# Start-up rework of the decoder kernel: split constant and weight loads, reordered first-batch preparation, rope sum moved to the vector engine, and a later slot for the max transpose

A Trainium2 kernel in raw Bass, reviewed for correctness before it was run.

## The reference

~~~python
import numpy as np
import jax
import jax.numpy as jnp
def _softmax(x, axis=-1):
    return jax.nn.softmax(x, axis=axis)
def _gelu(x):
    return jax.nn.gelu(x, approximate=True)
def _silu(x):
    return jax.nn.silu(x)
def _sigmoid(x):
    return jax.nn.sigmoid(x)
def _layernorm(x, axis=-1, eps=1e-05):
    m = jnp.mean(x, axis=axis, keepdims=True)
    v = jnp.var(x, axis=axis, keepdims=True)
    return (x - m) / jnp.sqrt(v + eps)
def _scatter_add(tgt, idx, src, axis=0):
    return tgt.at[idx].add(src)
def _segment_sum(src, seg, n):
    return jax.ops.segment_sum(src, seg, n)
kernel_name = 'mk_decoder_preln_d1_seqx_r8_4fdcaf'
def setup_inputs(seed: int=0):
    np.random.seed(seed)
    _w = jnp.asarray
    def _rec_inputs():
        import jax
        import jax.numpy as jnp
        _rk = jax.random.key(seed)
        x = 7.22e-05 + 1 * jax.random.normal(jax.random.fold_in(_rk, 1), (4, 256, 128), jnp.float32)
        _lenS = 256 - jax.random.randint(jax.random.fold_in(_rk, 7), (4,), 0, max(1, 256 // 4) + 1, jnp.int32)
        _lenS2 = 1601 - jax.random.randint(jax.random.fold_in(_rk, 8), (4,), 0, max(1, 1601 // 4) + 1, jnp.int32)
        _ctx_1024P = jax.random.normal(jax.random.fold_in(_rk, 11), (4, 16, 128), jnp.float32)
        _ctx_1024c = jax.random.dirichlet(jax.random.fold_in(_rk, 511), 0.3 * jnp.ones((16,), jnp.float32), (4, 1601))
        _ctx_1024t = jnp.einsum('bsk,bkd->bsd', _ctx_1024c, _ctx_1024P)
        _ctx_1024t = _ctx_1024t * jax.lax.rsqrt(jnp.mean(jnp.square(_ctx_1024t)) + 1e-12) * 0.953939
        ctx_1024 = 4.13588e-05 + 0.999923 * (_ctx_1024t + 0.3 * jax.random.normal(jax.random.fold_in(_rk, 611), (4, 1601, 128), jnp.float32))
        return (x, ctx_1024)
    x, ctx_1024 = _rec_inputs()
    def _L0_attn_setup():
        import jax, jax.numpy as jnp
        import numpy as np
        HEAD_DIM = 64
        ROPE_BASE = 10000.0
        def _rope(y):
            B, H, T, hd = y.shape
            theta = jnp.exp(jnp.log(ROPE_BASE) * jnp.arange(hd // 2, dtype=jnp.float32) / hd)
            args = jnp.arange(T, dtype=jnp.float32)[:, None] * theta
            c, s = (jnp.cos(args), jnp.sin(args))
            y2 = y.reshape(B, H, T, hd // 2, 2)
            x0, x1 = (y2[..., 0], y2[..., 1])
            return jnp.stack([x0 * c - x1 * s, x0 * s + x1 * c], axis=-1).reshape(B, H, T, hd)
        key = jax.random.key(seed)
        ks = jax.random.split(key, 5)
        B, T, D = (2, 256, 128)
        scale = 1.0 / np.sqrt(D)
        return {'x': jax.random.normal(ks[0], (B, T, D), dtype=jnp.float32), 'wq': jax.random.normal(ks[1], (D, D), dtype=jnp.float32) * scale, 'wk': jax.random.normal(ks[2], (D, D), dtype=jnp.float32) * scale, 'wv': jax.random.normal(ks[3], (D, D), dtype=jnp.float32) * scale, 'wo': jax.random.normal(ks[4], (D, D), dtype=jnp.float32) * scale}
    _L0_attn_all = _L0_attn_setup()
    _L0_attn_in = {k: v for k, v in _L0_attn_all.items() if k in ('wq', 'wk', 'wv', 'wo')}
    del _L0_attn_all
    def _L0_xattn_setup():
        import jax, jax.numpy as jnp
        import numpy as np
        EMBED_DIM = 128
        NUM_HEADS = 16
        HEAD_DIM = EMBED_DIM // NUM_HEADS
        B, S = (4, 256)
        key = jax.random.key(seed)
        ks = jax.random.split(key, 11)
        sc = 1.0 / np.sqrt(EMBED_DIM)
        return {'query': jax.random.normal(ks[0], (B, S, EMBED_DIM), jnp.float32), 'key': jax.random.normal(ks[1], (B, S, EMBED_DIM), jnp.float32), 'value': jax.random.normal(ks[2], (B, S, EMBED_DIM), jnp.float32), 'Wq': jax.random.normal(ks[3], (EMBED_DIM, EMBED_DIM), jnp.float32) * sc, 'Wk': jax.random.normal(ks[4], (EMBED_DIM, EMBED_DIM), jnp.float32) * sc, 'Wv': jax.random.normal(ks[5], (EMBED_DIM, EMBED_DIM), jnp.float32) * sc, 'Wo': jax.random.normal(ks[6], (EMBED_DIM, EMBED_DIM), jnp.float32) * sc, 'bq': jax.random.normal(ks[7], (EMBED_DIM,), jnp.float32) * 0.01, 'bk': jax.random.normal(ks[8], (EMBED_DIM,), jnp.float32) * 0.01, 'bv': jax.random.normal(ks[9], (EMBED_DIM,), jnp.float32) * 0.01, 'bo': jax.random.normal(ks[10], (EMBED_DIM,), jnp.float32) * 0.01}
    _L0_xattn_all = _L0_xattn_setup()
    _L0_xattn_in = {k: v for k, v in _L0_xattn_all.items() if k in ('Wq', 'Wk', 'Wv', 'Wo', 'bq', 'bk', 'bv', 'bo')}
    del _L0_xattn_all
    def _L0_ffn_setup():
        import jax, jax.numpy as jnp
        import numpy as np
        LORA_DIM = 16
        LORA_TOKEN_INDEX = 1
        B, S, D, H = (4, 256, 128, 512)
        key = jax.random.key(seed)
        ks = jax.random.split(key, 6)
        x = jax.random.normal(ks[0], (B, S, D), dtype=jnp.float32)
        W1 = jax.random.normal(ks[1], (H, D), dtype=jnp.float32) * 0.02
        b1 = jnp.zeros((H,), dtype=jnp.float32)
        W2 = jax.random.normal(ks[2], (D, H), dtype=jnp.float32) * 0.02
        b2 = jnp.zeros((D,), dtype=jnp.float32)
        scale = jnp.asarray(0.001, dtype=jnp.float32)
        return {'x': x, 'W1': W1, 'b1': b1, 'W2': W2, 'b2': b2, 'scale': scale}
    _L0_ffn_all = _L0_ffn_setup()
    _L0_ffn_in = {k: v for k, v in _L0_ffn_all.items() if k in ('W1', 'b1', 'W2', 'b2', 'scale')}
    del _L0_ffn_all
    return {'x': x, 'ctx_1024': ctx_1024, 'L0_attn_wq': _L0_attn_in['wq'], 'L0_attn_wk': _L0_attn_in['wk'], 'L0_attn_wv': _L0_attn_in['wv'], 'L0_attn_wo': _L0_attn_in['wo'], 'L0_xattn_Wq': _L0_xattn_in['Wq'], 'L0_xattn_Wk': _L0_xattn_in['Wk'], 'L0_xattn_Wv': _L0_xattn_in['Wv'], 'L0_xattn_Wo': _L0_xattn_in['Wo'], 'L0_xattn_bq': _L0_xattn_in['bq'], 'L0_xattn_bk': _L0_xattn_in['bk'], 'L0_xattn_bv': _L0_xattn_in['bv'], 'L0_xattn_bo': _L0_xattn_in['bo'], 'L0_ffn_W1': _L0_ffn_in['W1'], 'L0_ffn_b1': _L0_ffn_in['b1'], 'L0_ffn_W2': _L0_ffn_in['W2'], 'L0_ffn_b2': _L0_ffn_in['b2'], 'L0_ffn_scale': _L0_ffn_in['scale']}
def reference(x, ctx_1024, L0_attn_wq, L0_attn_wk, L0_attn_wv, L0_attn_wo, L0_xattn_Wq, L0_xattn_Wk, L0_xattn_Wv, L0_xattn_Wo, L0_xattn_bq, L0_xattn_bk, L0_xattn_bv, L0_xattn_bo, L0_ffn_W1, L0_ffn_b1, L0_ffn_W2, L0_ffn_b2, L0_ffn_scale):
    import jax
    import jax.numpy as jnp
    def _L0_attn_ref(x, wq, wk, wv, wo):
        import jax, jax.numpy as jnp
        import numpy as np
        HEAD_DIM = 64
        ROPE_BASE = 10000.0
        def _rope(y):
            B, H, T, hd = y.shape
            theta = jnp.exp(jnp.log(ROPE_BASE) * jnp.arange(hd // 2, dtype=jnp.float32) / hd)
            args = jnp.arange(T, dtype=jnp.float32)[:, None] * theta
            c, s = (jnp.cos(args), jnp.sin(args))
            y2 = y.reshape(B, H, T, hd // 2, 2)
            x0, x1 = (y2[..., 0], y2[..., 1])
            return jnp.stack([x0 * c - x1 * s, x0 * s + x1 * c], axis=-1).reshape(B, H, T, hd)
        B, T, D = x.shape
        hd = HEAD_DIM
        H = D // hd
        qk_scale = hd ** (-0.25)
        def split_heads(y):
            return y.reshape(B, T, H, hd).transpose(0, 2, 1, 3)
        q = split_heads(x @ wq.T) * qk_scale
        k = split_heads(x @ wk.T) * qk_scale
        v = split_heads(x @ wv.T)
        q, k = (_rope(q), _rope(k))
        mask = jnp.where(jnp.tril(jnp.ones((T, T), dtype=bool)), 0.0, -jnp.inf).astype(x.dtype)
        energy = jnp.einsum('bhtd,bhld->bhtl', q, k) + mask
        attn = jax.nn.softmax(energy, axis=-1)
        out = jnp.einsum('bhtl,bhld->bhtd', attn, v)
        out = out.transpose(0, 2, 1, 3).reshape(B, T, D)
        return out @ wo.T
    def _L0_xattn_ref(query, key, value, Wq, Wk, Wv, Wo, bq, bk, bv, bo):
        import jax, jax.numpy as jnp
        import numpy as np
        EMBED_DIM = 128
        NUM_HEADS = 16
        HEAD_DIM = EMBED_DIM // NUM_HEADS
        B, S = (4, 256)
        def split_heads(x):
            Bx, Sx, _ = x.shape
            return x.reshape(Bx, Sx, NUM_HEADS, HEAD_DIM).transpose(0, 2, 1, 3)
        Q = split_heads(query @ Wq + bq)
        K = split_heads(key @ Wk + bk)
        V = split_heads(value @ Wv + bv)
        scale = 1.0 / np.sqrt(HEAD_DIM).astype(np.float32)
        scores = jnp.einsum('bhqd,bhkd->bhqk', Q, K) * scale
        attn = jax.nn.softmax(scores, axis=-1)
        ctx = jnp.einsum('bhqk,bhkd->bhqd', attn, V)
        ctx = ctx.transpose(0, 2, 1, 3).reshape(query.shape[0], query.shape[1], EMBED_DIM)
        return ctx @ Wo + bo
    def _L0_ffn_ref(x, W1, b1, W2, b2, scale):
        import jax, jax.numpy as jnp
        import numpy as np
        LORA_DIM = 16
        LORA_TOKEN_INDEX = 1
        B, S, D, H = (4, 256, 128, 512)
        Bx, Sx, Dx = x.shape
        Hx = W1.shape[0]
        lt = jax.lax.dynamic_slice_in_dim(x, LORA_TOKEN_INDEX, LORA_DIM, axis=1)
        even = lt[:, ::2, :]
        odd = lt[:, 1::2, :]
        m1 = (even[:, :4, :, None] * odd[:, :4, None, :]).reshape(Bx, Hx, Dx)
        m2 = (even[:, 4:, :, None] * odd[:, 4:, None, :]).reshape(Bx, Dx, Hx)
        h = jnp.einsum('bsd,hd->bsh', x, W1) + scale * jnp.einsum('bsd,bhd->bsh', x, m1) + b1
        h = jax.nn.gelu(h, approximate=False)
        out = jnp.einsum('bsh,oh->bso', h, W2) + scale * jnp.einsum('bsh,boh->bso', h, m2) + b2
        return out
    x = x + _L0_attn_ref(_layernorm(x, axis=-1), L0_attn_wq, L0_attn_wk, L0_attn_wv, L0_attn_wo)
    x = x + _L0_xattn_ref(_layernorm(x, axis=-1), ctx_1024, ctx_1024, L0_xattn_Wq, L0_xattn_Wk, L0_xattn_Wv, L0_xattn_Wo, L0_xattn_bq, L0_xattn_bk, L0_xattn_bv, L0_xattn_bo)
    x = x + _L0_ffn_ref(_layernorm(x, axis=-1), L0_ffn_W1, L0_ffn_b1, L0_ffn_W2, L0_ffn_b2, L0_ffn_scale)
    return x
_drawn_inputs = setup_inputs
def setup_inputs(seed=0):
    import zlib
    import numpy as np
    out = dict(_drawn_inputs(seed))
    spreads = {'L0_ffn_b1': (0.0, 0.371), 'L0_ffn_b2': (0.0, 0.1)}
    factors = {'L0_xattn_bq': 30.118, 'L0_xattn_bk': 64.0, 'L0_xattn_bv': 5.471, 'L0_xattn_bo': 5.771}
    for name, (base, spread) in spreads.items():
        noise = np.random.default_rng([zlib.crc32(name.encode()), seed]).standard_normal(out[name].shape)
        drawn = base * np.exp(spread * noise) if base else spread * noise
        out[name] = jnp.asarray(drawn.astype(out[name].dtype))
    for name, factor in factors.items():
        out[name] = (out[name] * factor).astype(out[name].dtype)
    return out
~~~

## The kernel before

This version passed the check below.

Parts that the change does not touch are left out, as marked.

~~~python
from contextlib import ExitStack
import numpy as np
import concourse.bass as bass
from concourse import mybir
ALU = mybir.AluOpType
ACT = mybir.ActivationFunctionType
AX = mybir.AxisListType
F32 = mybir.dt.float32
BF16 = mybir.dt.bfloat16
P = 128
B = 4
S = 256
QT = S // P
D = 128
L = 1601
HA, DA = 2, 64
HX, DX = 16, 8
HF = 512
FJ = HF // P
EPS = 1e-5
UB = 4
KT_FULL = L // P
LAST = L - KT_FULL * P
KT = KT_FULL + 1
STEPS = KT_FULL // 2 + 1
GU = 4 * (STEPS - 1) + 2
GB = UB * GU
EB = 3
PB = 13
KC = 4
CW = (L + 3) // KC
LP = KC * CW
MU = 4 * QT * KC
AHEAD = (0, 8, 8, 8)
NR = 4
K_PART = (0, 1, 2, 0, 1, 0)
Q_PART = (0, 0, 0, 1, 1, 2)
TERMS = len(K_PART)
RUNS = ((0, 3), (3, 5), (5, 6))
TR = TERMS * DX
PR = 2 * TR
VW = DX + 1
VQ = 4 * VW
TWO_ONES = float(np.array([0x3F803F80], np.uint32).view(np.float32)[0])
VPAD = KT * VQ + 32 - VW
W_COLS, C_COLS = {}, {}
def _columns(table, items):
    at = 0
    for name, width in items:
        table[name] = (at, at + width)
        at += width
    return at
W_N = _columns(W_COLS, [("wq", D), ("wqs", D), ("wk", D), ("wks", D), ("wv", D), ("wo", D),
                        ("Wq", D), ("Wk", D), ("Wv", D), ("Wo", D), ("W1", HF), ("W2", FJ * D),
                        ("bq", 1), ("bk", 1), ("bv", 1), ("b1", FJ), ("bo", D), ("b2", D), ("scale", 1)])
C_N = _columns(C_COLS, [("ident", P), ("cos", 2 * S), ("sin", 2 * S), ("mask", 3 * P), ("pow", 2 * B), ("eps", QT), ("zero", 1),
                        ("selT", 4 * 16 + 4), ("selE2", 16), ("selR", 16), ("rmask", P), ("bmask", P)])
def constants():
    c = np.zeros((P, C_N), np.float32)
    def put(name, v):
        a, b = C_COLS[name]
        c[:v.shape[0], a:b] = v.reshape(v.shape[0], b - a)
    put("ident", np.eye(P, dtype=np.float32))
    theta = np.exp(np.log(np.float32(10000.0)) * np.arange(DA // 2, dtype=np.float32) / np.float32(DA))
    angle = np.arange(S, dtype=np.float32)[None, :] * theta.astype(np.float32)[:, None]
    row = np.arange(P)
    scale = np.float32(DA ** -0.25)
    cos = np.cos(angle)[(row % DA) // 2] * scale
    sin = np.sin(angle)[(row % DA) // 2] * scale * np.where(row % 2, 1.0, -1.0)[:, None]
    put("cos", np.concatenate([cos, cos], 1).astype(np.float32))
    put("sin", np.concatenate([sin, sin], 1).astype(np.float32))
    causal = np.where(np.tril(np.ones((P, P), bool)), 0.0, -1e30).astype(np.float32)
    put("mask", np.concatenate([causal, np.zeros((P, P), np.float32), causal], 1))
    put("pow", np.full((P, 2 * B), -0.5, np.float32))
    put("eps", np.full((P, QT), EPS, np.float32))
# ... lines 76 to 94 left out
PREP_SIDE = {
# ... lines 96 to 100 left out
    (1, 5, "end"): ["pT0", "pT1"],
    (1, 6, "mid"): ["V2", "V3"], (1, 6, "end"): ["av"],
    (2, 0, "end"): ["aT", "store"],
    (2, 1, "mid"): ["wo"],
    (2, 2, "mid"): ["ln2"], (2, 2, "end"): ["x2T"],
    (2, 3, "end"): ["q"],
    (2, 4, "end"): ["load"],
}
POST_SIDE = {
    (0, 1, "end"): ["OT"],
    (0, 2, "mid"): ["Wo"],
    (0, 3, "mid"): ["ln3"], (0, 3, "end"): ["x3T"],
    (0, 4, "mid"): ["selE", "sel"], (0, 4, "end"): ["T"],
    (0, 5, "end"): ["h0", "h1"],
    (0, 6, "mid"): ["T2"], (0, 6, "end"): ["out"],
}
PREP_ALL = ["ln1", "xT", "K0", "K1", "qk", "qks", "v", "K2", "K3", "e0", "e1", "V0", "V1", "soft", "pT0", "pT1",
            "V2", "V3", "av", "aT", "store", "wo", "ln2", "x2T", "q", "load"]
POST_ALL = ["OT", "Wo", "ln3", "x3T", "selE", "sel", "T", "h0", "h1", "T2", "out"]
QUOTA = [[6, 6, 6, 4, 2, 4, 4], [6, 6, 5, 4, 3, 4, 4], [6, 6, 6, 4, 2, 0, 0], [2, 9, 9, 8, 4, 4, 4]]
def unit_plan(u, prev=True, nxt=True, nxt2=True, prep=True, post=True):
    plan = []
    k, k2 = AHEAD[(u + 1) % UB], 0
    def side(step, where):
        for name in (PREP_SIDE.get((u, step, where), []) if prep else []):
            plan.append(("prep", name))
        for name in (POST_SIDE.get((u, step, where), []) if post else []):
            plan.append(("post", name))
    for step in range(STEPS):
        todo = []
        for _ in range(QUOTA[u][step]):
            if k < MU:
                todo += [("M", "M", 1, k)] if nxt else []
                k += 1
            else:
                todo += [("M", "M", 2, k2)] if nxt2 else []
                k2 += 1
        if step == 5 and nxt:
            plan.append(("mT", "mT"))
        if step == 6 and nxt:
            todo.append(("rows",))
        for half in range(2 if step < STEPS - 1 else 1):
            plan.append(("S", step, half))
            plan += todo[:2]
            todo = todo[2:]
        if step == 1 and prev:
            plan.append(("norm", "norm"))
        side(step, "mid")
        if step:
            plan.append(("PV", step - 1))
        elif prev:
            plan.append(("PVlast",))
        plan += todo
        side(step, "end")
    assert not nxt or (k == MU and (not nxt2 or k2 == AHEAD[(u + 2) % UB]))
    return plan
NO_SLOT = ("ln1", "ln2", "ln3", "soft", "store", "load")
def ring_uses(plan):
    return sum(1 for item in plan if item[0] in ("M", "mT", "norm", "prep", "post") and item[1] not in NO_SLOT)
START_PLAN = ([("prep", name) for name in PREP_ALL] + [("M", "M", 1, k) for k in range(MU)] + [("mT", "mT")] +
              [("M", "M", 2, k) for k in range(AHEAD[1])] + [("rows",)])
FIRST_PLAN = unit_plan(0, prev=False, prep=False, post=False)
END_PLAN = [("PVlast",), ("norm", "norm")] + [("post", name) for name in POST_ALL]
BODY_USES = sum(ring_uses(unit_plan(u)) for u in (1, 2, 3, 0))
START_USES = ring_uses(START_PLAN) + ring_uses(FIRST_PLAN)
def slot_uses(uses, s):
    return (uses - s + NR - 1) // NR
class Ring:
    def __init__(self):
# ... lines 170 to 172 left out
    def take(self, name):
# ... lines 174 to 179 left out
        return s, before
    def of(self, name):
        return self.named[name]
def bank_free_count(b, i):
# ... lines 184 to 216 left out
def decoder_kernel(nc, x, ctx_t, weights, consts, out):
    k_rows = nc.dram_tensor("k_rows", (B, TERMS, D, L), BF16, kind="Internal").ap()
    q_rows = nc.dram_tensor("q_rows", (B, TERMS, D, S), BF16, kind="Internal").ap()
    with ExitStack() as ctx:
        def sb(name, shape, dt=F32):
            return ctx.enter_context(nc.sbuf_tensor(name, shape, dt))
        def sem(name):
            return ctx.enter_context(nc.semaphore(name))
# ... lines 225 to 286 left out
        xn3_t = sb("xn3_t", [P, S])
        even1 = sb("even1", [4, HF])
        odd_cols = sb("odd_cols", [P, 4 * 16 + 4])
        even2_r = sb("even2_r", [16, 32, 4])
        even2_s = sb("even2_s", [16, 32])
        even2 = sb("even2", [16, 4, 32])
        t1_rows = sb("t1_rows", [4, S])
        t2_rows = sb("t2_rows", [16, S])
        hidden = sb("hidden", [P, FJ, S])
        y_out = sb("y_out", [P, QT, D])
        ring = [ctx.enter_context(nc.psum_tensor(f"ring{i}", [P, 512], F32)) for i in range(NR)]
        score = [ctx.enter_context(nc.psum_tensor(f"score{i}", [P, 512], F32)) for i in range(EB)]
        wsum = ctx.enter_context(nc.psum_tensor("wsum", [P, 512], F32))
        weights_in = sem("weights_in")
        consts_in = sem("consts_in")
        x_in = sem("x_in")
        pads_set = sem("pads_set")
        unit_set = sem("unit_set")
        ident_set = sem("ident_set")
        bq_set = sem("bq_set")
        filled = [sem(f"filled{i}") for i in range(NR)]
        drained = [sem(f"drained{i}") for i in range(NR)]
        stats1_set = sem("stats1_set")
        mv1_set = sem("mv1_set")
        var1_set = sem("var1_set")
        rstd1_set = sem("rstd1_set")
        ctx_in = sem("ctx_in")
        xn1_done = sem("xn1_done")
        qk_done = sem("qk_done")
        rowmax_done = sem("rowmax_done")
        soft_done = sem("soft_done")
# ... lines 318 to 337 left out
        max_split = sem("max_split")
        scores_ready = sem("scores_ready")
        probs_done = sem("probs_done")
        pv_done = sem("pv_done")
        unit_ctx_done = sem("unit_ctx_done")
        unit_rsum_done = sem("unit_rsum_done")
        block = ctx.enter_context(nc.Block())
        @block.sync
        def _(sp):
            clock = Ring()
            sp.dma_start(x_all[:, :, :, :].rearrange("p b q d -> p (b q) d"),
                         x.rearrange("b (q p) d -> p (b q) d", p=P)).then_inc(x_in, 16)
            sp.dma_start(c_sb[:, :], consts).then_inc(consts_in, 16)
            sp.dma_start(w_sb[:, :], weights).then_inc(weights_in, 16)
            def wait_drained(name):
                s, n = clock.of(name)
                sp.wait_ge(drained[s], n + 1)
            def wait_unit_free(b, u):
                if isinstance(b, int) and b == 0:
                    sp.wait_ge(unit_set, u + 1)
                else:
                    sp.wait_ge(pv_done, STEPS * (UB * (b - 1) + u + 1))
            def load_keys(b, u):
                if u == 0:
                    sp.wait_ge(keys_written, 16 * len(RUNS) * (b + 1))
                wait_unit_free(b, u)
                for par in range(2):
                    at = 2 * DX * (2 * u + par)
                    sp.dma_start(k_unit[TR * par:TR * (par + 1), u, :],
                                 k_rows[b, :, at:at + 2 * DX, :].rearrange("t (d h) n -> t d (h n)", h=2))\
                        .then_inc(unit_in[u], 16)
            def load_queries(b, u):
                if u == 0:
                    sp.wait_ge(queries_written, 16 * len(RUNS) * (b + 1))
                for par in range(2):
                    at = 2 * DX * (2 * u + par)
# ... lines 374 to 376 left out
            def load_values(b, u):
                if u == 0:
                    wait_drained("V3")
                sp.dma_start(v_unit[:, u, 0:KT * VQ], v_aug[:, u, :, :, :].rearrange("p t j c -> p (t j c)"))\
                    .then_inc(values_in[u], 16)
# ... lines 382 to 385 left out
            def do(item, b, u):
                kind = item[0]
                if kind in ("M", "norm", "mT", "prep", "post") and item[1] not in NO_SLOT:
                    clock.take(item[1])
                if kind == "norm" and item[1] == "norm":
                    if u == 3 and not (isinstance(b, int) and b == B - 1):
                        load_unit(b + 1, 1)
                    elif u == 0 and not (isinstance(b, int) and b == B):
                        load_unit(b, 2)
                        load_unit(b, 3)
                elif kind == "prep":
                    nb, name = b + 1, item[1]
                    if name == "ln1":
                        sp.dma_start(ctx_sb[:, 0:L], ctx_t[nb, :, :]).then_inc(ctx_in, 16)
                    elif name == "store":
                        sp.wait_ge(k_split, 8 * (nb + 1))
                        for t0, t1 in RUNS:
                            sp.dma_start(k_rows[nb, t0:t1, :, :].rearrange("t r n -> r t n"),
                                         k_parts[:, 0:t1 - t0, 0:L]).then_inc(keys_written, 16)
                        load_keys(nb, 0)
                        load_values(nb, 0)
                    elif name == "q":
                        sp.wait_ge(q_split, 4 * (nb + 1))
                        for t0, t1 in RUNS:
                            sp.dma_start(q_rows[nb, t0:t1, :, :].rearrange("t r n -> r t n"),
                                         q_parts[:, Q_PART[t0], :].unsqueeze(1).to_broadcast([P, t1 - t0, S]))\
                                .then_inc(queries_written, 16)
                        load_queries(nb, 0)
                    elif name == "load" and not isinstance(nb, int):
                        pass
                    elif name == "load":
                        for unit in range(1, UB):
                            load_unit(nb, unit)
                elif kind == "post" and item[1] == "out":
                    wait_drained("out")
                    sp.dma_start(out[b - 1, :, :].rearrange("(q p) d -> p q d", p=P), y_out[:, :, :])\
                        .then_inc(y_free, 16)
            run(sp, do, clock)
            sp.wait_ge(y_free, 16 * (B + 1))
        @block.gpsimd
        def _(pool):
            g = nc.gpsimd
            clock = Ring()
            g.memset(ctx_sb[:, L:LP], 0.0)
            g.memset(v_aug[:, :, :, :, :].rearrange("p u t j c -> p (u t j c)"), 1.0)
            g.memset(v_unit[:, :, KT * VQ:VPAD], 0.0).then_inc(pads_set, 1)
            g.memset(y_out[:, :, :], 0.0).then_inc(y_free, 16)
            pool.wait_ge(consts_in, 16)
            pool.wait_ge(mv1_set, B * QT)
            g.tensor_scalar(var1[:, :], mv1[:, :, :, 1].rearrange("p b q -> p (b q)"), EPS, None, ALU.add)\
                .then_inc(var1_set, 1)
            pool.wait_ge(var1_set, 1)
            g.tensor_tensor(rstd1[:, :, :].rearrange("p b q -> p (b q)"), var1[:, :], C("pow"), ALU.pow)\
                .then_inc(rstd1_set, 1)
            pool.wait_ge(weights_in, 16)
            g.tensor_scalar(bq_scaled[:, :], W("bq"), DX ** -0.5, None, ALU.mult).then_inc(bq_set, 1)
            def wait_drained(name):
                s, n = clock.of(name)
                pool.wait_ge(drained[s], n + 1)
            def first_part(to, src):
                return g.tensor_tensor(to, src, C("zero").to_broadcast([P, src.shape[1]]), ALU.add)
            def do(item, b, u):
                kind = item[0]
                if kind in ("M", "norm", "mT", "prep", "post") and item[1] not in NO_SLOT:
                    clock.take(item[1])
                if kind == "prep":
                    nb, name = b + 1, item[1]
                    if name == "qks":
                        wait_drained("qk")
                        wait_drained("qks")
                        g.tensor_tensor(qk_rot[:, :], rope_a[:, :], rope_b[:, :], ALU.add).then_inc(qk_done, 1)
                    elif name in ("K1", "K3"):
                        h = int(name[1]) // 2
                        cols = slice(2 * CW * h, 2 * CW * (h + 1))
                        wait_drained(name)
                        first_part(k_parts[:, 0, cols], k_full[:, cols]).then_inc(k_split, 1)
                        pool.wait_ge(k_split, 8 * nb + 4 * h + 1)
                        g.tensor_tensor(k_rest[:, cols], k_full[:, cols], k_parts[:, 0, cols], ALU.subtract)\
                            .then_inc(k_split, 1)
                        pool.wait_ge(k_split, 8 * nb + 4 * h + 2)
                        first_part(k_parts[:, 1, cols], k_rest[:, cols]).then_inc(k_split, 1)
                        pool.wait_ge(k_split, 8 * nb + 4 * h + 3)
                        g.tensor_tensor(k_parts[:, 2, cols], k_rest[:, cols], k_parts[:, 1, cols], ALU.subtract)\
                            .then_inc(k_split, 1)
                    elif name == "wo":
                        pool.wait_ge(mv2_set, QT * (nb + 1))
                        g.tensor_tensor(var2[:, :], mv2[:, :, 1], C("eps"), ALU.add).then_inc(var2_set, 1)
                        pool.wait_ge(var2_set, nb + 1)
                        g.tensor_tensor(rstd2[:, :], var2[:, :], C("pow")[:, 0:QT], ALU.pow).then_inc(rstd2_set, 1)
                elif kind == "post" and item[1] == "Wo":
                    pb = b - 1
                    pool.wait_ge(mv3_set, QT * (pb + 1))
                    g.tensor_tensor(var3[:, :], mv3[:, :, 1], C("eps"), ALU.add).then_inc(var3_set, 1)
                    pool.wait_ge(var3_set, pb + 1)
                    g.tensor_tensor(rstd3[:, :], var3[:, :], C("pow")[:, 0:QT], ALU.pow).then_inc(rstd3_set, 1)
            run(pool, do, clock)
        @block.vector
        def _(dve):
            v_ = nc.vector
            clock = Ring()
            dve.wait_ge(x_in, 16)
            for i in range(B * QT):
                v_.bn_stats(stats1[:, i, :], x_all[:, i // QT, i % QT, :]).then_inc(stats1_set, 1)
            for i in range(B * QT):
                dve.wait_ge(stats1_set, i + 1)
                v_.bn_aggr(mv1[:, i // QT, i % QT, :], stats1[:, i, :]).then_inc(mv1_set, 1)
            dve.wait_ge(consts_in, 16)
            v_.tensor_copy(ident_bf[:, :], C("ident")).then_inc(ident_set, 1)
            for u in range(UB):
                v_.memset(k_unit[PR:P, u, :].bitcast(F32), TWO_ONES)
                v_.memset(q_unit[:, u, :, :, :].rearrange("p a h n -> p (a h n)").bitcast(F32), 0.0)\
                    .then_inc(unit_set, 1)
            def take(name):
                s, n = clock.take(name)
                dve.wait_ge(filled[s], n + 1)
                return s, n
            def do(item, b, u):
                kind = item[0]
                if kind == "M":
                    mb, mu = unit_at(b, u, item[2])
                    k, par = item[3], mu % 2
# ... lines 507 to 510 left out
                    if k == MU - 1:
                        dve.wait_ge(drained[s], n + 1)
                        v_.tensor_reduce(neg_max[:, par, :],
                                         part_max[:, par, :, :, :, :].rearrange("p q a h c -> p (q a h) c"),
                                         AX.X, ALU.max, negate=True).then_inc(unit_max_done, 1)
                        v = UB * mb + mu
                        dve.wait_ge(unit_max_done, v + 1)
                        v_.tensor_copy(max_parts[:, :, 0], neg_max[:, par, :]).then_inc(max_split, 1)
                        dve.wait_ge(max_split, 4 * v + 1)
                        v_.tensor_tensor(max_rest[:, :], neg_max[:, par, :], max_parts[:, :, 0], ALU.subtract)\
                            .then_inc(max_split, 1)
                        dve.wait_ge(max_split, 4 * v + 2)
                        v_.tensor_copy(max_parts[:, :, 1], max_rest[:, :]).then_inc(max_split, 1)
                        dve.wait_ge(max_split, 4 * v + 3)
                        v_.tensor_tensor(max_parts[:, :, 2], max_rest[:, :], max_parts[:, :, 1], ALU.subtract)\
                            .then_inc(max_split, 1)
                elif kind == "norm":
                    pb, pu = unit_at(b, u, -1)
                    s, n = take("norm")
                    got = ring[s][:, 0:S].rearrange("p (q j c) -> p q j c", q=QT, j=4)
                    v_.reciprocal(unit_rsum[:, pu % 2, :, :], got[:, :, :, DX]).then_inc(unit_rsum_done, 1)
                    dve.wait_ge(unit_rsum_done, UB * pb + pu + 1)
                    for q in range(QT):
                        last = v_.tensor_tensor(
                            x_ctx[:, q, 4 * DX * pu:4 * DX * (pu + 1)].rearrange("p (j c) -> p j c", j=4),
                            got[:, q, :, 0:DX], unit_rsum[:, pu % 2, q, :].unsqueeze(2).to_broadcast([P, 4, DX]), ALU.mult)
                    last.then_inc(drained[s], 1)
                elif kind == "prep":
                    prep(item[1], b + 1)
                elif kind == "post":
                    post(item[1], b - 1)
                elif kind == "mT":
                    clock.take("mT")
            def prep(name, nb):
                if name == "ln1":
                    dve.wait_ge(rstd1_set, 1)
                    for q in range(QT):
                        last = v_.tensor_scalar(xn1[:, q, :], x_all[:, nb, q, :], mv1[:, nb, q, 0:1],
                                                rstd1[:, nb, q:q + 1], ALU.subtract, ALU.mult)
                    last.then_inc(xn1_done, 1)
                elif name == "qk":
                    s, n = take(name)
                    v_.tensor_tensor(rope_a[:, :], ring[s][:, :], C("cos"), ALU.mult).then_inc(drained[s], 1)
                elif name == "qks":
                    s, n = take(name)
                    v_.tensor_tensor(rope_b[:, :], ring[s][:, :], C("sin"), ALU.mult).then_inc(drained[s], 1)
                elif name in ("e0", "e1"):
                    h = int(name[1])
                    s, n = take(name)
                    v_.tensor_tensor(energy[:, h, :], ring[s][:, 0:3 * P], C("mask"), ALU.add)\
                        .then_inc(drained[s], 1)
                    if h == HA - 1:
                        for h in range(HA):
                            s, n = clock.of(f"e{h}")
                            dve.wait_ge(drained[s], n + 1)
                        v_.tensor_reduce(neg_rowmax[:, 0, :], energy[:, :, 0:P], AX.X, ALU.max, negate=True)
                        v_.tensor_reduce(neg_rowmax[:, 1, :], energy[:, :, P:3 * P], AX.X, ALU.max, negate=True)\
                            .then_inc(rowmax_done, 1)
                elif name == "q":
                    clock.take(name)
                    s, n = clock.of(name)
                    dve.wait_ge(drained[s], n + 1)
                    v_.tensor_copy(q_parts[:, 0, :], q_full[:, :]).then_inc(q_split, 1)
                    dve.wait_ge(q_split, 4 * nb + 1)
                    v_.tensor_tensor(q_rest[:, :], q_full[:, :], q_parts[:, 0, :], ALU.subtract).then_inc(q_split, 1)
                    dve.wait_ge(q_split, 4 * nb + 2)
                    v_.tensor_copy(q_parts[:, 1, :], q_rest[:, :]).then_inc(q_split, 1)
                    dve.wait_ge(q_split, 4 * nb + 3)
                    v_.tensor_tensor(q_parts[:, 2, :], q_rest[:, :], q_parts[:, 1, :], ALU.subtract)\
                        .then_inc(q_split, 1)
                elif name == "av":
                    dve.wait_ge(soft_done, nb + 1)
                    v_.reciprocal(prob_rsum[:, :, :], prob_sum[:, :, :]).then_inc(prsum_done, 1)
                    dve.wait_ge(prsum_done, nb + 1)
                    s, n = take(name)
                    v_.tensor_tensor(attn_out[:, :, :].rearrange("p q (h c) -> p (q h) c", h=HA),
# ... lines 587 to 589 left out
                elif name == "wo":
                    s, n = take(name)
                    v_.tensor_tensor(x1[:, :, :].rearrange("p q d -> p (q d)"), ring[s][:, 0:S],
                                     x_all[:, nb, :, :].rearrange("p q d -> p (q d)"), ALU.add)\
                        .then_inc(drained[s], 1)
                    dve.wait_ge(drained[s], n + 1)
                    for q in range(QT):
                        v_.bn_stats(stats2[:, q, :], x1[:, q, :]).then_inc(stats2_set, 1)
                    dve.wait_ge(stats2_set, QT * (nb + 1))
                    v_.tensor_tensor(x1_bo[:, nb, :, :], x1[:, :, :],
                                     W("bo").unsqueeze(1).to_broadcast([P, QT, D]), ALU.add)
                    for q in range(QT):
                        v_.bn_aggr(mv2[:, q, :], stats2[:, q, :]).then_inc(mv2_set, 1)
                elif name == "ln2":
                    dve.wait_ge(rstd2_set, nb + 1)
                    for q in range(QT):
                        last = v_.tensor_scalar(xn2[:, q, :], x1[:, q, :], mv2[:, q, 0:1], rstd2[:, q:q + 1],
# ... lines 607 to 610 left out
            def post(name, pb):
                if name == "Wo":
                    s, n = take(name)
                    v_.tensor_tensor(x2[:, :, :].rearrange("p q d -> p (q d)"), ring[s][:, 0:S],
                                     x1_bo[:, pb, :, :].rearrange("p q d -> p (q d)"), ALU.add)\
                        .then_inc(drained[s], 1)
                    dve.wait_ge(drained[s], n + 1)
                    for q in range(QT):
                        v_.bn_stats(stats3[:, q, :], x2[:, q, :]).then_inc(stats3_set, 1)
                    dve.wait_ge(stats3_set, QT * (pb + 1))
                    v_.tensor_tensor(x2_b2[:, :, :], x2[:, :, :],
                                     W("b2").unsqueeze(1).to_broadcast([P, QT, D]), ALU.add)
                    for q in range(QT):
                        v_.bn_aggr(mv3[:, q, :], stats3[:, q, :]).then_inc(mv3_set, 1)
                elif name == "ln3":
                    dve.wait_ge(rstd3_set, pb + 1)
                    for q in range(QT):
                        last = v_.tensor_scalar(xn3[:, q, :], x2[:, q, :], mv3[:, q, 0:1], rstd3[:, q:q + 1],
# ... lines 629 to 634 left out
                elif name == "sel":
                    s, n = take(name)
                    v_.tensor_copy(odd_cols[:, :], ring[s][:, P:P + 68])
                    v_.tensor_tensor(even2_r[:, :, :].rearrange("p j r -> p (j r)"), ring[s][0:16, 0:P],
                                     C("rmask", 16), ALU.mult).then_inc(drained[s], 1)
                    dve.wait_ge(drained[s], n + 1)
                    v_.tensor_reduce(even2_s[:, :], even2_r[:, :, :], AX.X, ALU.add).then_inc(even2_done, 1)
                    dve.wait_ge(even2_done, 2 * pb + 1)
                    v_.scalar_tensor_tensor(out=even2[:, :, :],
                                            in0=even2_s[:, :].unsqueeze(1).to_broadcast([16, 4, 32]),
# ... lines 645 to 647 left out
                elif name == "out":
                    dve.wait_ge(y_free, 16 * (pb + 1))
                    s, n = take(name)
                    v_.tensor_tensor(y_out[:, :, :].rearrange("p q d -> p (q d)"), ring[s][:, 0:S],
# ... lines 652 to 657 left out
        def _(act):
# ... lines 659 to 664 left out
            def do(item, b, u):
# ... lines 666 to 677 left out
                elif kind == "PVlast":
                    pb, pu = unit_at(b, u, -1)
                    act.wait_ge(pv_done, STEPS * (UB * pb + pu + 1))
                    a_.activation(unit_ctx[:, :], wsum[:, 0:S], ACT.Copy).then_inc(unit_ctx_done, 1)
                elif kind == "mT":
# ... lines 683 to 692 left out
            def prep(name, nb):
# ... lines 694 to 736 left out
                elif name == "q":
                    act.wait_ge(bq_set, 1)
                    s, n = take(name)
                    a_.activation(q_full[:, :], ring[s][:, 0:S], ACT.Identity, bias=bq_scaled[:, :],
                                  scale=DX ** -0.5).then_inc(drained[s], 1)
                elif name not in NO_SLOT:
                    clock.take(name)
# ... lines 744 to 767 left out
        def _(pe):
            mm, turn = nc.tensor.matmul, nc.tensor.transpose
            clock = Ring()
            pe.wait_ge(consts_in, 16)
            pe.wait_ge(weights_in, 16)
            pe.wait_ge(ident_set, 1)
            def take(name, after=()):
                earlier = [clock.of(a) for a in after]
                s, n = clock.take(name)
                for slot, m in earlier:
                    if slot != s:
                        pe.wait_ge(drained[slot], m + 1)
                if not (isinstance(n, int) and n == 0):
                    pe.wait_ge(drained[s], n)
                return s, n
            def products(step, b, u):
                v = UB * b + u
                pe.wait_ge(probs_done, GU * v + min(4 * (step + 1), GU))
                if step == 0:
                    pe.wait_ge(values_in[u], 16 * (b + 1))
                    if not (isinstance(v, int) and v == 0):
                        pe.wait_ge(unit_ctx_done, v)
                for half in range(2 if step < STEPS - 1 else 1):
                    t = 2 * step + half
# ... lines 792 to 797 left out
            def do(item, b, u):
                kind = item[0]
                if kind == "S":
# ... lines 801 to 803 left out
                    for hp in range(2):
                        i = GU * u + 2 * t + hp
                        free = bank_free_count(b, i)
                        if free is not None:
                            pe.wait_ge(probs_done, free)
                        mm(score[i % EB][0:keys, :], k_unit[:, u, L * hp + P * t:L * hp + P * t + keys],
                           q_unit[:, u, :, hp, :],
                           start=True, stop=True).then_inc(scores_ready, 1)
                elif kind == "rows":
                    s, n = clock.of("mT")
                    pe.wait_ge(drained[s], n + 1)
                elif kind == "M":
                    mb, mu = unit_at(b, u, item[2])
                    k = item[3]
                    hp, q, c, par = k // (2 * QT * KC), k // (2 * KC) % QT, k // 2 % KC, k % 2
                    if k == 0:
                        pe.wait_ge(unit_in[mu], 64 * (mb + 1))
                    s, n = take("M")
                    mm(ring[s][:, 0:CW], q_unit[0:PR, mu, par, hp, P * q:P * (q + 1)],
                       k_unit[0:PR, mu, L * hp + (CW - 1) * c:L * hp + (CW - 1) * c + CW], start=True, stop=True)\
                        .then_inc(filled[s], 1)
                elif kind == "mT":
                    mb, mu = unit_at(b, u, 1)
                    pe.wait_ge(max_split, 4 * (UB * mb + mu + 1))
                    s, n = take("mT")
                    for par in range(2):
# ... lines 830 to 839 left out
                elif kind == "norm":
                    pb, pu = unit_at(b, u, -1)
                    pe.wait_ge(unit_ctx_done, UB * pb + pu + 1)
                    s, n = take("norm")
                    for q in range(QT):
# ... lines 845 to 855 left out
            def prep(name, nb):
                if name == "xT":
                    pe.wait_ge(xn1_done, nb + 1)
                    turn_tokens(name, xn1)
                elif name in ("qk", "qks"):
# ... lines 861 to 870 left out
                elif name in ("e0", "e1"):
                    pe.wait_ge(qk_done, nb + 1)
                    h = int(name[1])
                    rows = slice(DA * h, DA * (h + 1))
# ... lines 875 to 879 left out
                elif name in ("pT0", "pT1"):
                    pe.wait_ge(soft_done, nb + 1)
                    s, n = take(name)
                    for i in range(3):
# ... lines 884 to 904 left out
                elif name == "x2T":
                    pe.wait_ge(xn2_done, nb + 1)
                    turn_tokens(name, xn2)
                elif name == "q":
                    s, n = take(name, ("x2T",))
                    mm(ring[s][:, 0:S], W("Wq"), xn2_t[:, :], start=True, stop=True).then_inc(filled[s], 1)
                elif name in ("K0", "K1", "K2", "K3"):
                    pe.wait_ge(ctx_in, 16 * (nb + 1))
                    pe.wait_ge(pads_set, 1)
                    s, n = take(name)
                    at = CW * int(name[1])
                    mm(ring[s][:, 0:CW], W("Wk"), ctx_sb[:, at:at + CW], start=True, stop=True)\
                        .then_inc(filled[s], 1)
                elif name in ("V0", "V1", "V2", "V3"):
                    s, n = take(name)
                    t0 = 4 * int(name[1])
                    for t in range(t0, min(t0 + 4, KT)):
                        keys = P if t < KT_FULL else LAST
                        last = mm(ring[s][0:keys, D * (t - t0):D * (t - t0 + 1)],
                                  ctx_sb[:, P * t:P * t + keys], W("Wv"), start=True, stop=True)
                    last.then_inc(filled[s], 1)
            def post(name, pb):
                if name == "OT":
                    turn_tokens(name, x_ctx, ("norm",))
                elif name == "Wo":
                    s, n = take(name, ("OT",))
                    for q in range(QT):
                        last = mm(ring[s][:, D * q:D * (q + 1)], x_ctx_t[:, P * q:P * (q + 1)], W("Wo"),
                                  start=True, stop=True)
                    last.then_inc(filled[s], 1)
                elif name == "x3T":
                    pe.wait_ge(xn3_done, pb + 1)
                    turn_tokens(name, xn3)
                elif name == "selE":
                    s, n = take(name)
                    for i in range(4):
                        last = mm(ring[s][0:4, P * i:P * (i + 1)], C("selR")[:, 4 * i:4 * (i + 1)], xn3[:, 0, :],
                                  start=True, stop=True)
# ... lines 943 to 965 left out
                elif name == "out":
                    pe.wait_ge(even2_done, 2 * (pb + 1))
                    s, n = take(name, ("T2",))
                    for q in range(QT):
# ... lines 970 to 977 left out
def kernel(**inputs):
# ... lines 979 to 1002 left out
    args = [nc.dram_tensor(name, v.shape, mybir.dt.from_np(v.dtype), kind="ExternalInput").ap()
            for name, v in arrays.items()]
    out = nc.dram_tensor("out", (B, S, D), F32, kind="ExternalOutput").ap()
# ... lines 1006 to 1009 left out
~~~

## The change

The change shortens the time before the first useful matmul and takes small stalls out of the steady state. Constants and weights are packed so that the early columns arrive in short first DMAs, while the rope and mask tables and the output and FFN weights follow under their own semaphores. The first batch's preparation is reordered so that self-attention runs ahead of most of the context work, and the memsets of the unit buffers are spread between its steps. The rope addition moves from GpSimd to the vector engine, and the `mT` transpose is issued after step 5's `PV` and M items so that PE does not wait early for the max.

~~~diff
--- before.py
+++ after.py
@@ -49,13 +49,16 @@
     for name, width in items:
         table[name] = (at, at + width)
         at += width
     return at
-W_N = _columns(W_COLS, [("wq", D), ("wqs", D), ("wk", D), ("wks", D), ("wv", D), ("wo", D),
-                        ("Wq", D), ("Wk", D), ("Wv", D), ("Wo", D), ("W1", HF), ("W2", FJ * D),
-                        ("bq", 1), ("bk", 1), ("bv", 1), ("b1", FJ), ("bo", D), ("b2", D), ("scale", 1)])
-C_N = _columns(C_COLS, [("ident", P), ("cos", 2 * S), ("sin", 2 * S), ("mask", 3 * P), ("pow", 2 * B), ("eps", QT), ("zero", 1),
+W_N = _columns(W_COLS, [("Wk", D), ("bq", 1), ("bk", 1), ("bv", 1), ("bo", D), ("wq", D), ("wqs", D), ("wk", D), ("wks", D),
+                        ("wv", D), ("wo", D), ("Wq", D), ("Wv", D),
+                        ("Wo", D), ("W1", HF), ("W2", FJ * D), ("b1", FJ), ("b2", D), ("scale", 1)])
+C_N = _columns(C_COLS, [("ident", P), ("pow", 2 * B), ("eps", QT), ("zero", 1),
+                        ("cos", 2 * S), ("sin", 2 * S), ("mask", 3 * P),
                         ("selT", 4 * 16 + 4), ("selE2", 16), ("selR", 16), ("rmask", P), ("bmask", P)])
+W_FIRST = W_COLS["Wv"][1]
+C_FIRST = C_COLS["zero"][1]
 def constants():
     c = np.zeros((P, C_N), np.float32)
     def put(name, v):
         a, b = C_COLS[name]
@@ -113,10 +116,10 @@
     (0, 4, "mid"): ["selE", "sel"], (0, 4, "end"): ["T"],
     (0, 5, "end"): ["h0", "h1"],
     (0, 6, "mid"): ["T2"], (0, 6, "end"): ["out"],
 }
-PREP_ALL = ["ln1", "xT", "K0", "K1", "qk", "qks", "v", "K2", "K3", "e0", "e1", "V0", "V1", "soft", "pT0", "pT1",
-            "V2", "V3", "av", "aT", "store", "wo", "ln2", "x2T", "q", "load"]
+PREP_ALL = ["ln1", "xT", "qk", "qks", "K0", "K1", "v", "e0", "e1", "K2", "K3", "soft", "V0", "pT0", "pT1",
+            "av", "V1", "aT", "V2", "wo", "V3", "store", "ln2", "x2T", "q", "load"]
 POST_ALL = ["OT", "Wo", "ln3", "x3T", "selE", "sel", "T", "h0", "h1", "T2", "out"]
 QUOTA = [[6, 6, 6, 4, 2, 4, 4], [6, 6, 5, 4, 3, 4, 4], [6, 6, 6, 4, 2, 0, 0], [2, 9, 9, 8, 4, 4, 4]]
 def unit_plan(u, prev=True, nxt=True, nxt2=True, prep=True, post=True):
     plan = []
@@ -134,10 +137,8 @@
                 k += 1
             else:
                 todo += [("M", "M", 2, k2)] if nxt2 else []
                 k2 += 1
-        if step == 5 and nxt:
-            plan.append(("mT", "mT"))
         if step == 6 and nxt:
             todo.append(("rows",))
         for half in range(2 if step < STEPS - 1 else 1):
             plan.append(("S", step, half))
@@ -150,11 +151,14 @@
             plan.append(("PV", step - 1))
         elif prev:
             plan.append(("PVlast",))
         plan += todo
+        if step == 5 and nxt:
+            plan.append(("mT", "mT"))
         side(step, "end")
     assert not nxt or (k == MU and (not nxt2 or k2 == AHEAD[(u + 2) % UB]))
     return plan
+SET_AFTER = ("ln1", "e1", "av", "ln2")
 NO_SLOT = ("ln1", "ln2", "ln3", "soft", "store", "load")
 def ring_uses(plan):
     return sum(1 for item in plan if item[0] in ("M", "mT", "norm", "prep", "post") and item[1] not in NO_SLOT)
 START_PLAN = ([("prep", name) for name in PREP_ALL] + [("M", "M", 1, k) for k in range(MU)] + [("mT", "mT")] +
@@ -297,9 +301,11 @@
         ring = [ctx.enter_context(nc.psum_tensor(f"ring{i}", [P, 512], F32)) for i in range(NR)]
         score = [ctx.enter_context(nc.psum_tensor(f"score{i}", [P, 512], F32)) for i in range(EB)]
         wsum = ctx.enter_context(nc.psum_tensor("wsum", [P, 512], F32))
         weights_in = sem("weights_in")
+        out_weights_in = sem("out_weights_in")
         consts_in = sem("consts_in")
+        tables_in = sem("tables_in")
         x_in = sem("x_in")
         pads_set = sem("pads_set")
         unit_set = sem("unit_set")
         ident_set = sem("ident_set")
@@ -346,10 +352,12 @@
         def _(sp):
             clock = Ring()
             sp.dma_start(x_all[:, :, :, :].rearrange("p b q d -> p (b q) d"),
                          x.rearrange("b (q p) d -> p (b q) d", p=P)).then_inc(x_in, 16)
-            sp.dma_start(c_sb[:, :], consts).then_inc(consts_in, 16)
-            sp.dma_start(w_sb[:, :], weights).then_inc(weights_in, 16)
+            sp.dma_start(c_sb[:, 0:C_FIRST], consts[:, 0:C_FIRST]).then_inc(consts_in, 16)
+            sp.dma_start(w_sb[:, 0:W_FIRST], weights[:, 0:W_FIRST]).then_inc(weights_in, 16)
+            sp.dma_start(ctx_sb[:, 0:L], ctx_t[0, :, :]).then_inc(ctx_in, 16)
+            sp.dma_start(c_sb[:, C_FIRST:C_N], consts[:, C_FIRST:C_N]).then_inc(tables_in, 16)
             def wait_drained(name):
                 s, n = clock.of(name)
                 sp.wait_ge(drained[s], n + 1)
             def wait_unit_free(b, u):
@@ -394,9 +402,9 @@
                         load_unit(b, 2)
                         load_unit(b, 3)
                 elif kind == "prep":
                     nb, name = b + 1, item[1]
-                    if name == "ln1":
+                    if name == "ln1" and not isinstance(nb, int):
                         sp.dma_start(ctx_sb[:, 0:L], ctx_t[nb, :, :]).then_inc(ctx_in, 16)
                     elif name == "store":
                         sp.wait_ge(k_split, 8 * (nb + 1))
                         for t0, t1 in RUNS:
@@ -410,13 +418,12 @@
                             sp.dma_start(q_rows[nb, t0:t1, :, :].rearrange("t r n -> r t n"),
                                          q_parts[:, Q_PART[t0], :].unsqueeze(1).to_broadcast([P, t1 - t0, S]))\
                                 .then_inc(queries_written, 16)
                         load_queries(nb, 0)
-                    elif name == "load" and not isinstance(nb, int):
-                        pass
-                    elif name == "load":
+                    elif name == "load" and isinstance(nb, int):
                         for unit in range(1, UB):
                             load_unit(nb, unit)
+                        sp.dma_start(w_sb[:, W_FIRST:W_N], weights[:, W_FIRST:W_N]).then_inc(out_weights_in, 16)
                 elif kind == "post" and item[1] == "out":
                     wait_drained("out")
                     sp.dma_start(out[b - 1, :, :].rearrange("(q p) d -> p q d", p=P), y_out[:, :, :])\
                         .then_inc(y_free, 16)
@@ -449,13 +456,9 @@
                 if kind in ("M", "norm", "mT", "prep", "post") and item[1] not in NO_SLOT:
                     clock.take(item[1])
                 if kind == "prep":
                     nb, name = b + 1, item[1]
-                    if name == "qks":
-                        wait_drained("qk")
-                        wait_drained("qks")
-                        g.tensor_tensor(qk_rot[:, :], rope_a[:, :], rope_b[:, :], ALU.add).then_inc(qk_done, 1)
-                    elif name in ("K1", "K3"):
+                    if name in ("K1", "K3"):
                         h = int(name[1]) // 2
                         cols = slice(2 * CW * h, 2 * CW * (h + 1))
                         wait_drained(name)
                         first_part(k_parts[:, 0, cols], k_full[:, cols]).then_inc(k_split, 1)
@@ -490,9 +493,9 @@
                 dve.wait_ge(stats1_set, i + 1)
                 v_.bn_aggr(mv1[:, i // QT, i % QT, :], stats1[:, i, :]).then_inc(mv1_set, 1)
             dve.wait_ge(consts_in, 16)
             v_.tensor_copy(ident_bf[:, :], C("ident")).then_inc(ident_set, 1)
-            for u in range(UB):
+            def set_unit(u):
                 v_.memset(k_unit[PR:P, u, :].bitcast(F32), TWO_ONES)
                 v_.memset(q_unit[:, u, :, :, :].rearrange("p a h n -> p (a h n)").bitcast(F32), 0.0)\
                     .then_inc(unit_set, 1)
             def take(name):
@@ -536,8 +539,10 @@
                             got[:, q, :, 0:DX], unit_rsum[:, pu % 2, q, :].unsqueeze(2).to_broadcast([P, 4, DX]), ALU.mult)
                     last.then_inc(drained[s], 1)
                 elif kind == "prep":
                     prep(item[1], b + 1)
+                    if isinstance(b, int) and b == -1 and item[1] in SET_AFTER:
+                        set_unit(SET_AFTER.index(item[1]))
                 elif kind == "post":
                     post(item[1], b - 1)
                 elif kind == "mT":
                     clock.take("mT")
@@ -548,13 +553,18 @@
                         last = v_.tensor_scalar(xn1[:, q, :], x_all[:, nb, q, :], mv1[:, nb, q, 0:1],
                                                 rstd1[:, nb, q:q + 1], ALU.subtract, ALU.mult)
                     last.then_inc(xn1_done, 1)
                 elif name == "qk":
+                    dve.wait_ge(tables_in, 16)
                     s, n = take(name)
                     v_.tensor_tensor(rope_a[:, :], ring[s][:, :], C("cos"), ALU.mult).then_inc(drained[s], 1)
                 elif name == "qks":
                     s, n = take(name)
                     v_.tensor_tensor(rope_b[:, :], ring[s][:, :], C("sin"), ALU.mult).then_inc(drained[s], 1)
+                    for part in ("qk", "qks"):
+                        s, n = clock.of(part)
+                        dve.wait_ge(drained[s], n + 1)
+                    v_.tensor_tensor(qk_rot[:, :], rope_a[:, :], rope_b[:, :], ALU.add).then_inc(qk_done, 1)
                 elif name in ("e0", "e1"):
                     h = int(name[1])
                     s, n = take(name)
                     v_.tensor_tensor(energy[:, h, :], ring[s][:, 0:3 * P], C("mask"), ALU.add)\
@@ -926,8 +936,10 @@
             def post(name, pb):
                 if name == "OT":
                     turn_tokens(name, x_ctx, ("norm",))
                 elif name == "Wo":
+                    pe.wait_ge(out_weights_in, 16)
+                    pe.wait_ge(tables_in, 16)
                     s, n = take(name, ("OT",))
                     for q in range(QT):
                         last = mm(ring[s][:, D * q:D * (q + 1)], x_ctx_t[:, P * q:P * (q + 1)], W("Wo"),
                                   start=True, stop=True)
~~~

## The check

The check is the build for the chip, then a run in the instruction-level simulator with its race detector on. The run must end, and the outputs must be finite and agree with the reference within bounds. The ways it can end:

A. it passes
B. a data race: two accesses to the same memory (SBUF, PSUM or DRAM) that nothing orders, a PSUM bank conflict among them
C. a semaphore race: a wait that different increments can meet, or an increment or clear that is not ordered with a wait and can change what the wait sees
D. deadlock or hang: instructions wait on each other for ever, whether the build finds the cycle, the simulator stops, or the run times out
E. NaN or inf turns up in an output or on the way
F. wrong values: finite, but they differ from the reference by more than the check allows
G. a read of memory that was never written or still holds another tile's data, or an access out of bounds
H. the build refuses the kernel: no space, an operand or instruction that the hardware rules do not allow, or a check of the builder such as low-precision accumulation
I. the chip stops the program with an error

## The review, before the run

**Split loads (most new ordering).**
- `C_FIRST` covers `ident`, `pow`, `eps` and `zero`, 128+8+2+1 = 139 columns. Every constant that the shown Pool and start-up code reads is among them.
- `cos`, `sin` and `mask` are read by DVE. It executes `dve.wait_ge(tables_in, 16)` at `qk`, before all three, and the same wait covers `rmask` and `bmask` later.
- PE's `selR`, `selT` and `selE2` come after post `Wo`, which waits for `tables_in`.
- `W_FIRST` ends after `Wv`. Preparation needs `Wk`, `bq`, `bk`, `bo`, `wq`..`wo`, `Wq` and `Wv`, and `bv` is there too; all lie below it.
- The late part is `Wo`, `W1`, `W2`, `b1`, `b2` and `scale`. PE waits for `out_weights_in` before its `Wo` matmul. DVE's read of `b2` follows `take("Wo")`, so it is ordered through `filled`. `b1` and `scale` come later on the same chain.
- The late DMA is issued once, at `load` with an integer `nb`, which only the start plan has. It waits on nothing that depends on post work.
- The DMA ranges and the ranges being read are disjoint columns.

**Context load.** The first `ctx_in` increment moves to the head of SP, and `ln1` now loads only for a symbolic `nb`. That is still one 16 per batch against `16 * (nb + 1)`. The pad memset covers `L:LP` and the DMA covers `0:L`, so they are disjoint. For later batches SP has waited for `k_split`, `keys_written` and V3's drain before it refills `ctx_sb`.

**Unit memsets.** `unit_set` still reaches 4, now after `ln1`, `e1`, `av` and `ln2`. `load_keys(0,0)` at `store` needs 1. Units 1 to 3 at `load` need 2, 3 and 4. All four memsets precede DVE's `q` item, so SP's wait on `q_split` also orders them before the query DMAs. Up to its `q` item DVE waits on nothing from those loads, so there is no cycle. No preamble shown waits for `unit_set`.

**Rope sum on DVE.** It waits for both drain counts, so `rope_a` and `rope_b` are complete. `qk_done` keeps one increment per batch. Overwriting `qk_rot` in the next batch is safe: DVE has taken the new `qk` fill, which PE issues after the earlier `e1` matmul. `rope_a` is overwritten only after `e0`'s fill, which itself needs `qk_done`.

**Start order.** The old and new `PREP_ALL` both hold 26 names, so `START_USES` and the slot arithmetic are unchanged. The dependencies keep their order:
- `xT` precedes `qk`, and `qks` precedes `e0`.
- `e1` precedes `soft`, then `pT0` and `pT1`, then `av`, `aT` and `wo`.
- K3 and V3 precede `store`, and V0 to V3 stay in sequence on ACT.

All engines walk the same list, and the visible waits name earlier items or an upstream stage of the same item.

**mT moved.** With `MU` = 32, the quotas finish the next unit by step 4 in every unit: 8+24 for units 0, 1 and 2, and 0+32 for unit 3. So `max_split` is due before `mT`, and `rows` still follows in step 6. The M items now ahead of `mT` belong to the unit after next. Their `unit_in` loads come from `norm` in step 1, or from the start plan, and need no `mT`. `max_parts` is overwritten only after a later k=31 fill, which PE issues after the transpose has read it. `mT` writes `q_unit` rows for the maxima, while M reads only rows `0:PR`. The ring count per unit is unchanged.

**Shapes, space, numerics.** There are no new buffers, only two more semaphores against the 256 on the core, of which some are reserved. The reordered columns stay aligned to 4 bytes. No arithmetic changes apart from the engine that does one fp32 add.

**Least trust.** The host-side packing of `weights` is not shown. A fixed concatenation order there would break under the new `W_COLS`, but `constants()` packs by name and the tables exist for that use. Next comes any hidden ACT read of the late columns without a PE fill before it. ACT's unshown preamble is about long enough for its `take` helper alone.

Chances: A 0.88, B 0.04, C 0.01, D 0.02, E 0.005, F 0.02, G 0.015, H 0.01, I 0.00.

Forecast: A.

## The result

The version passed the check.

## Which parts matter

Each of these was run through the same check:

- the change without its part at lines 398 to 457 (from `if name == "ln1":`) of the kernel before: failed with a data race ("RaceCondition: Single-core race (core 0) / WRITE(ctx_sb) without proper synchronization with prior op WRITE(ctx_sb) that updates ctx_in to 16, but this WRITE only waited on ctx_in >= 0. Both are SDMA packets (numbered per (queue, engine) ring, over the whole run, in the order their producers registered them): prior is packets on HWDGE queue of SP (qSPDynamicHW) engines 0,1,2,3,4,5,6,7,8,9,10,11,12,13,14,15 (#3 on engine 0); current is packets on HWDGE queue of SP (qSPDynamicHW) engines 0,1,2,3,4,5,6,7,8,9,10,11,12,13,14,15 (#5 on engine 0): same ring (en")
- the change without its part at lines 552 to 930 (from `s, n = take(name)`) of the kernel before: failed with a data race ("RaceCondition: Single-core race (core 0) / READ(c_sb) without proper synchronization with prior op WRITE(c_sb) that updates tables_in to 16, but this READ only waited on tables_in >= 0. The prior op is SDMA packets on HWDGE queue of SP (qSPDynamicHW) engines 0,1,2,3,4,5,6,7,8,9,10,11,12,13,14,15 (#4 on engine 0). / Prior Instruction I-56 :  SP DMACopy out=[dt.float32@c_sb_set+139:[[1903, 128], [1, 1764]]] in=[dt.float32@consts_set+139:[[1903, 128], [1, 1764]]] queue=qSPDynamicHW mode=Copy oob_is_err=True cce_op=AluOpType.bypass single_packet=False ant_dg")

## Why

The version passed, so the race detector found no unordered access in that run. The two runs with a part left out show that this depends on two groups of lines. Each group holds several edits, so neither run isolates a single line.

**First context load.** SP now issues `sp.dma_start(ctx_sb[:, 0:L], ctx_t[0, :, :]).then_inc(ctx_in, 16)` at its head, and `ln1` loads only under `not isinstance(nb, int)`. Each batch therefore still adds one 16, and PE's `pe.wait_ge(ctx_in, 16 * (nb + 1))` keeps its meaning.

Without the part that begins at `if name == "ln1":`, the check reported a race: "WRITE(ctx_sb) without proper synchronization with prior op WRITE(ctx_sb) that updates ctx_in to 16". Both writes came from SP's own queue, and issue order alone did not satisfy the detector. This agrees with the Trainium skill's page "DMA: Bandwidth & Descriptors", which says two DMAs on one engine and queue may finish their writes out of order.

**Split tables.** `C_FIRST` is 128 + 8 + 2 + 1 = 139, and the late DMA carries 1764 columns. The tool text shows the same numbers, `c_sb_set+139` and `[1, 1764]`, inside a row of 1903. DVE is ordered by `dve.wait_ge(tables_in, 16)` at `qk`, before `cos`, `sin` and `mask`. PE is ordered by its own `pe.wait_ge(tables_in, 16)` at post `Wo`, before `selR`.

With the part from `s, n = take(name)` left out, a read of `c_sb` raced with that DMA: "this READ only waited on tables_in >= 0". That part holds both `tables_in` waits, the `out_weights_in` wait and the rope sum, and the printed text does not say which read was caught.

**Late weights.** `W_FIRST` is 1283 and the late DMA carries the other 1285 columns. `pe.wait_ge(out_weights_in, 16)` stands before the `Wo` matmul. DVE's read of `b2` follows `take(name)` in post `Wo`, so it comes behind PE's fill. Dropping this wait alone was not run.

**Rope sum.** DVE waits on its own drain counts for `qk` and `qks` before it adds. Without them, back-to-back DVE work would read `rope_a` and `rope_b` with no semaphore between (not run). `qk_done` still rises once per batch because the Pool branch is gone. Keeping both branches would raise it twice and give `qk_rot` two writers.

**Unit memsets.** `set_unit` runs after `ln1`, `e1`, `av` and `ln2`, all ahead of DVE's `q`. `load_keys` for unit u waits for `unit_set` at u + 1, so the four increments match the four waits in order. A memset placed after an item that needs unit loads could close a cycle (not run).

**mT.** The quotas bring the next unit to 32 items by step 4: 8 + 24 for units 0, 1 and 2, and 0 + 32 for unit 3. DVE therefore produces `max_split` before `mT` in plan order. The M items now ahead of it belong to the unit after next, whose loads were issued at `norm` or in the start plan. `("rows",)` still follows in step 6.

**Not settled.** The new `PREP_ALL`, the placement of the memsets and the move of `mT` were not left out one at a time. Their safety rests on the pass and on the code. Whether start-up became shorter is not shown.

## On a chip

Nothing shown measures time, so the pass leaves open whether the start is faster on a chip. The Trainium skill's page "VectorE: DVE Perf Modes" describes a hang around instructions whose two SBUF inputs start in different quadrants. In the code, the new DVE add takes `rope_a[:, :]` and `rope_b[:, :]` from their first partition, so it does not look like such an instruction, but no chip run is shown.

## The review in hindsight

The forecast was right. The deciding step was to pair each new DMA with the first reader of its columns, and to see that the hoisted context load replaced the old one: "That is still one 16 per batch against `16 * (nb + 1)`." Both runs with a part left out failed at places the review had closed, a second `ctx_sb` load and a `c_sb` read with no `tables_in` wait.

The quota count for `mT` was also worked out correctly.

The doubts it kept, the host-side packing and reads of late columns on ACT, were named as unseen and given little weight; the pass answers them for this run. No real flaw stands out.

## What to carry to other kernels

When one large load is split to start earlier, list every column range and find the first reader on each engine, and give each the new semaphore or a chain behind a wait on it. When a load is hoisted, remove its old copy, because a second write from the same queue is not ordered by issue order and the detector reports a race. When an operation moves to the engine that produces its inputs, keep a wait on those producers, since program order alone does not make a same-engine read safe.
